# A change to a kernel

A Trainium2 kernel in Tile for eight cores. Each change is traced through the code before it is run; then its result is given, and at the end why.

## The inputs

From the reference program:

~~~python
kernel_name = 'mk_adaln_attn_ffn_d1_seqx_r8_6647e6'
~~~

The reference program's inputs, by name, type and shape, before any split over the cores:

~~~text
x: bfloat16 [4, 256, 128]
fside_Bx1x1024x16_0: bfloat16 [4, 1, 128, 16]
cond_1024: bfloat16 [4, 128]
L0_cond_W: bfloat16 [128, 128]
L0_cond_fc_bias: bfloat16 [128]
L0_attn_Wq: bfloat16 [128, 1024]
L0_attn_Wkv: bfloat16 [128, 2048]
L0_attn_Wo: bfloat16 [1024, 128]
L0_attn_bo: bfloat16 [128]
L0_attn_rel_emb: bfloat16 [129, 64]
L0_cond2_W_z: bfloat16 [128, 128]
L0_cond2_U_z: bfloat16 [128, 128]
L0_cond2_C_z: bfloat16 [128, 128]
L0_cond2_b_z: bfloat16 [128]
L0_cond2_W_r: bfloat16 [128, 128]
L0_cond2_U_r: bfloat16 [128, 128]
L0_cond2_C_r: bfloat16 [128, 128]
L0_cond2_b_r: bfloat16 [128]
L0_cond2_W: bfloat16 [128, 128]
L0_cond2_U: bfloat16 [128, 128]
L0_cond2_C: bfloat16 [128, 128]
L0_cond2_b: bfloat16 [128]
L0_ffn_gate_w: bfloat16 [8, 128]
L0_ffn_w_gate: bfloat16 [8, 64, 128]
L0_ffn_w_up: bfloat16 [8, 64, 128]
L0_ffn_w_down: bfloat16 [8, 128, 64]
~~~

## The kernel

This version passes the check below.

~~~python
import concourse.bass as bass
from concourse import mybir
from contextlib import ExitStack
F32 = mybir.dt.float32
F32R = mybir.dt.float32r
BF = mybir.dt.bfloat16
AF = mybir.ActivationFunctionType
OP = mybir.AluOpType
AX = mybir.AxisListType
PSUM = bass.MemoryType.PSUM
T = 256
NQ = 128
H = 16
SWEEPS = [BF] * 4 + [F32R] * 3 + [F32]
CHUNKS = [(0, 86), (86, 86), (172, 84)]
def input_shard_spec():
    batch = ("core_a", "core_b")
    return {
        "x": (batch, None, None),
        "fside_Bx1x1024x16_0": (batch, None, None, None),
        "cond_1024": (batch, None),
    }
def raw(ap, dt):
    return ap.bitcast(F32) if dt == F32R else ap
def kernel(tc, ins, outs):
    nc = tc.nc
    out = outs[0]
    pid = nc.vector.partition_id()
    par = pid % 2
    batch = pid // 2
    with ExitStack() as es:
        sb = es.enter_context(tc.tile_pool(name="sb", bufs=1))
        wk = es.enter_context(tc.tile_pool(name="wk", bufs=2))
        def col(ap):
            return ap.rearrange("(p o) -> p o", o=1)
        x = ins["x"]
        xt = sb.tile([128, 2, 128], BF, name="xt")
        fs = sb.tile([128, 16], BF, name="fs")
        W = sb.tile([128, 128], BF, name="W")
        cc0 = sb.tile([128, 2], BF, name="cc0")
        Wq = sb.tile([128, 1024], BF, name="Wq")
        Wk = sb.tile([128, 1024], BF, name="Wk")
        rel = sb.tile([128, 2, 64], BF, name="rel")
        Wv = sb.tile([128, 1024], BF, name="Wv")
        Wo = sb.tile([128, 8, 128], BF, name="Wo")
        bo = sb.tile([1, 128], BF, name="bo")
        dummy = sb.tile([1, 1], F32, name="dummy")
        nc.vector.memset(dummy[:], 0.0)
        nc.sync.dma_start(out=fs[:], in_=ins["fside_Bx1x1024x16_0"][0, 0])
        nc.scalar.dma_start(out=W[:], in_=ins["L0_cond_W"][:, :])
        nc.sync.dma_start(out=xt[:], in_=x[0].rearrange("(j p) d -> p j d", p=128))
        nc.scalar.activation(dummy[:], dummy[:], AF.Erf)
        nc.sync.dma_start(out=Wk[:], in_=ins["L0_attn_Wkv"][:, 0:1024])
        nc.scalar.dma_start(out=cc0[:, 0:1], in_=col(ins["L0_cond_fc_bias"][:]))
        nc.sync.dma_start(out=Wq[:], in_=ins["L0_attn_Wq"][:, :])
        nc.scalar.dma_start(out=cc0[:, 1:2], in_=col(ins["cond_1024"][0]))
        nc.sync.dma_start(out=rel[:, 0], in_=ins["L0_attn_rel_emb"][1:129, :])
        nc.sync.dma_start(out=rel[:, 1], in_=ins["L0_attn_rel_emb"][0:128, :])
        nc.sync.dma_start(out=Wv[:], in_=ins["L0_attn_Wkv"][:, 1024:2048])
        nc.sync.dma_start(out=Wo[:], in_=ins["L0_attn_Wo"].rearrange("(k p) d -> p k d", p=128))
        nc.sync.dma_start(out=bo[:], in_=ins["L0_attn_bo"][:].rearrange("(o p) -> o p", o=1))
        Cs = sb.tile([128, 3, 128], BF, name="Cs")
        brow = sb.tile([1, 3, 128], BF, name="brow")
        Ws = sb.tile([128, 3, 128], BF, name="Ws")
        Us = sb.tile([128, 3, 128], BF, name="Us")
        for t, kind in ((Cs, "C"), (Ws, "W"), (Us, "U")):
            for i, suffix in enumerate(["_z", "", "_r"]):
                nc.sync.dma_start(out=t[:, i], in_=ins["L0_cond2_" + kind + suffix][:, :])
        for i, suffix in enumerate(["_z", "", "_r"]):
            nc.sync.dma_start(out=brow[:, i], in_=ins["L0_cond2_b" + suffix][:].rearrange("(o p) -> o p", o=1))
        gate = sb.tile([8, 128], BF, name="gate")
        nc.sync.dma_start(out=gate[:], in_=ins["L0_ffn_gate_w"][:, :])
        wg = sb.tile([128, 4, 128], BF, name="wg")
        nc.sync.dma_start(out=wg[:], in_=ins["L0_ffn_w_gate"].rearrange("(k e) i d -> (e i) k d", e=2))
        wu = sb.tile([128, 4, 128], BF, name="wu")
        nc.sync.dma_start(out=wu[:], in_=ins["L0_ffn_w_up"].rearrange("(k e) i d -> (e i) k d", e=2))
        wd = sb.tile([128, 8, 64], BF, name="wd")
        nc.sync.dma_start(out=wd[:], in_=ins["L0_ffn_w_down"].rearrange("e d i -> d e i"))
        zero = sb.tile([128, 512], BF, name="zero")
        ident = sb.tile([128, 128], BF, name="ident")
        identf = sb.tile([128, 128], F32, name="identf")
        anti = sb.tile([128, 128], BF, name="anti")
        onerow = sb.tile([128, 256], BF, name="onerow")
        gbr = sb.tile([128, 3, 128], BF, name="gbr")
        hbs = []
        for i, dt in enumerate(SWEEPS + [F32]):
            hbs.append(sb.tile([128, T + 2], dt, name=f"hb{i}"))
        v2 = sb.tile([128, 2, H, 130], F32R, name="v2")
        mine = sb.tile([128, 2, NQ], BF, name="mine")
        seen = sb.tile([128, 9], F32, name="seen")
        wgT = sb.tile([128, 512], BF, name="wgT")
        wuT = sb.tile([128, 512], BF, name="wuT")
        wdT = sb.tile([128, 4, 128], BF, name="wdT")
        gateT = sb.tile([128, 8], F32, name="gateT")
        order = tc.manual_schedule(engines={mybir.EngineType.PE, mybir.EngineType.Activation,
                                            mybir.EngineType.DVE, mybir.EngineType.Pool})
        pa = es.enter_context(tc.tile_pool(name="pa", bufs=6, space=PSUM))
        def pt(cols=512, rows=128):
            return pa.tile([128, 512], F32, name="b", tag="b")[:rows, :cols]
        def pl(cols=512):
            return pa.tile([128, 512], F32, name="l", tag="l", bufs=2)[:, :cols]
        with order:
            nc.vector.memset(zero[:], 0.0)
            nc.vector.tensor_copy(mine[:, 0, 0:1], zero[:, bass.ds(par, 1)])
            nc.vector.tensor_copy(mine[:, 0, 0:1], zero[:, bass.ds(1 - par, 1)])
            nc.gpsimd.memset(ident[:], 0.0)
            nc.gpsimd.affine_select(out=ident[:], in_=ident[:], compare_op=OP.not_equal, fill=1.0,
                                    base=0, pattern=[[-1, 128]], channel_multiplier=1)
            nc.gpsimd.memset(anti[:], 0.0)
            nc.gpsimd.affine_select(out=anti[:], in_=anti[:], compare_op=OP.not_equal, fill=1.0,
                                    base=-127, pattern=[[1, 128]], channel_multiplier=1)
            nc.gpsimd.memset(onerow[:], 1.0)
            nc.gpsimd.memset(gbr[:], 0.0)
            nc.gpsimd.memset(seen[:, 0:1], 0.0)
            def warm(n, cols=128):
                idle = pl()
                for i in range(n):
                    nc.tensor.matmul(idle[:, 0:cols], lhsT=zero[:, 0:128], rhs=zero[:, 0:cols], start=True, stop=True)
            warm(6, 512)
            pf_ = pt(128, 16)
            nc.tensor.matmul(pf_, lhsT=fs[:], rhs=ident[:], start=True, stop=True)
            fsT = sb.tile([16, 128], BF, name="fsT")
            nc.vector.tensor_copy(fsT[:], pf_)
            fsTs = sb.tile([16, 128], BF, name="fsTs")
            nc.vector.tensor_scalar(fsTs[:], pf_, 1.0 / 2048.0, None, op0=OP.mult)
            xT = sb.tile([128, T], BF, name="xT")
            p = pt(256)
            for j in range(2):
                nc.tensor.matmul(p[:, j * 128:(j + 1) * 128], lhsT=xt[:, j], rhs=ident[:], start=True, stop=True)
            warm(2)
            pA = pt(128)
            nc.tensor.matmul(pA, lhsT=W[:], rhs=ident[:], start=True, stop=False)
            nc.tensor.matmul(pA, lhsT=fsT[:], rhs=fsTs[:], start=False, stop=True)
            nc.scalar.copy(xT[:], p)
            A2 = sb.tile([128, 2, 128], BF, name="A2")
            nc.vector.tensor_copy(A2[:, 0], pA)
            nc.vector.tensor_tensor(A2[:, 1], pA, A2[:, 0], op=OP.subtract)
            yb = sb.tile([128, 2], F32, name="yb")
            nc.vector.tensor_tensor(yb[:, 0:1], cc0[:, 0:1], cc0[:, 1:2], op=OP.add)
            nc.vector.tensor_scalar(yb[:, 1:2], yb[:, 0:1], 0.5 ** 0.5, None, op0=OP.mult)
            warm(8)
            py, py2 = pt(T), pt(T)
            for q in (py, py2):
                nc.tensor.matmul(q, lhsT=A2[:, 0], rhs=xT[:], start=True, stop=False)
                nc.tensor.matmul(q, lhsT=A2[:, 1], rhs=xT[:], start=False, stop=True)
            Wqd = sb.tile([128, H, 2, 64], BF, name="Wqd")
            nc.gpsimd.tensor_copy(Wqd[:, :, 0], Wq[:].rearrange("p (h d) -> p h d", h=H))
            nc.vector.tensor_copy(Wqd[:, :, 1], Wq[:].rearrange("p (h d) -> p h d", h=H))
            wkT = sb.tile([128, H, 128], BF, name="wkT")
            wkp = []
            for g in range(4):
                p = pt()
                for i in range(4):
                    h = g * 4 + i
                    for a in range(2):
                        nc.tensor.matmul(p[a * 64:(a + 1) * 64, i * 128:(i + 1) * 128],
                                         lhsT=Wk[:, h * 64:(h + 1) * 64], rhs=ident[:], start=True, stop=True)
                wkp.append(p)
            wide = sb.tile([128, 450], BF, name="wide")
            ext = sb.tile([128, 448], BF, name="ext")
            xq = sb.tile([128, NQ], BF, name="xq")
            pw = pt(129)
            for a in range(2):
                nc.tensor.matmul(pw[a * 64:(a + 1) * 64, 0:128], lhsT=rel[:, 0], rhs=anti[:], start=True, stop=True)
                nc.tensor.matmul(pw[a * 64:(a + 1) * 64, 128:129], lhsT=rel[:, 1], rhs=ident[:, 0:1], start=True, stop=True)
            erf = sb.tile([128, T], F32, name="erf")
            nc.scalar.activation(erf[:], py, AF.Erf, bias=yb[:, 1:2], scale=0.5 ** 0.5)
            yh = sb.tile([128, T], F32, name="yh")
            nc.vector.tensor_scalar(yh[:], py2, yb[:, 0:1], 0.5, op0=OP.add, op1=OP.mult)
            nc.scalar.copy(wide[:, 191:320], pw[:, 0:129])
            c = sb.tile([128, T], F32, name="c")
            nc.vector.scalar_tensor_tensor(c[:], erf[:], 1.0, yh[:], op0=OP.add, op1=OP.mult)
            cT = sb.tile([128, 2, T], BF, name="cT")
            cq = sb.tile([128, 2, NQ], BF, name="cq")
            own = c[:].rearrange("p (n a) -> p n a", a=2)[:, :, bass.ds(par, 1)]
            nc.scalar.copy(cT[:, 0], c[:])
            nc.vector.tensor_copy(cq[:, 0].unsqueeze(2), own)
            nc.vector.tensor_tensor(cq[:, 1].unsqueeze(2), own, cq[:, 0].unsqueeze(2), op=OP.subtract)
            nc.gpsimd.tensor_tensor(cT[:, 1], c[:], cT[:, 0], op=OP.subtract)
            qs = sb.tile([128, H, NQ], BF, name="qs")
            gT = sb.tile([128, 2, H, NQ], BF, name="gT")
            def query_mm(g, cq):
                p = pt()
                for i in range(4):
                    w = Wqd[:, g * 4 + i].rearrange("p a d -> p (a d)")
                    o = p[:, i * 128:(i + 1) * 128]
                    nc.tensor.matmul(o, lhsT=w, rhs=cq[:, 0], start=True, stop=False)
                    nc.tensor.matmul(o, lhsT=w, rhs=cq[:, 1], start=False, stop=True)
                return p
            def query_out(g, p):
                dst = qs[:, g * 4:(g + 1) * 4].rearrange("p h n -> p (h n)")
                nc.scalar.copy(dst, p)
                nc.vector.tensor_tensor(dst[64:128], p[64:128], dst[64:128], op=OP.subtract)
            def g_mm(g):
                p = pt()
                for i in range(4):
                    h = g * 4 + i
                    nc.tensor.matmul(p[:, i * 128:(i + 1) * 128], lhsT=wkT[:, h], rhs=qs[:, h], start=True, stop=True)
                return p
            def g_out(g, p):
                hi = gT[:, 0, g * 4:(g + 1) * 4].rearrange("p h n -> p (h n)")
                lo = gT[:, 1, g * 4:(g + 1) * 4].rearrange("p h n -> p (h n)")
                nc.scalar.copy(hi, p)
                nc.vector.tensor_tensor(lo, p, hi, op=OP.subtract)
            def v_mm(j, g):
                p = pl()
                for s in range(2):
                    nc.tensor.matmul(p, lhsT=cT[:, s, j * 128:(j + 1) * 128],
                                     rhs=Wv[:, g * 512:(g + 1) * 512], start=(s == 0), stop=(s == 1))
                return p
            def v_out(j, g, p):
                pv = p.rearrange("p (h d) -> p h d", h=8)
                hi = v2[:, j, g * 8:(g + 1) * 8, 0:64]
                nc.scalar.copy(hi, pv)
                nc.vector.tensor_tensor(v2[:, j, g * 8:(g + 1) * 8, 64:128], pv, hi.bitcast(F32), op=OP.subtract)
            P = sb.tile([128, 2, H, NQ], F32R, name="P")
            def scores(b, j, ext):
                s = pt()
                sv = s.rearrange("p (h n) -> p h n", h=H)
                cols = slice(b * 32, (b + 1) * 32)
                if (b, j) in ((0, 1), (3, 0)):
                    o = 320 if j else 0
                    nc.tensor.matmul(s, lhsT=ext[:, o:o + 128], rhs=qs[:, :, cols],
                                     start=True, stop=False, skip_group_check=True)
                else:
                    for n in range(32):
                        i = b * 32 + n
                        o = 254 - 2 * i + 128 * j
                        nc.tensor.matmul(sv[:, :, n], lhsT=ext[:, o:o + 128], rhs=qs[:, :, i],
                                         start=(n == 0), stop=False, skip_group_check=True)
                for k in range(2):
                    nc.tensor.matmul(s, lhsT=cT[:, k, j * 128:(j + 1) * 128], rhs=gT[:, 0, :, cols],
                                     start=False, stop=False, skip_group_check=True)
                nc.tensor.matmul(s, lhsT=cT[:, 0, j * 128:(j + 1) * 128], rhs=gT[:, 1, :, cols],
                                 start=False, stop=True, skip_group_check=True)
                return sv
            qp = [query_mm(g, cq) for g in range(4)]
            for g in range(4):
                wk_copy = nc.scalar.copy if g % 2 else nc.vector.tensor_copy
                wk_copy(wkT[:, g * 4:(g + 1) * 4].rearrange("p h d -> p (h d)"), wkp[g])
            vp0 = v_mm(0, 0)
            for g in range(4):
                query_out(g, qp[g])
            nc.gpsimd.tensor_copy(wide[:, 0:191], wide[:, 191:192].to_broadcast([128, 191]))
            nc.gpsimd.tensor_copy(wide[:, 320:450], wide[:, 319:320].to_broadcast([128, 130]))
            nc.gpsimd.memset(v2[:, :, :, 128:129].bitcast(F32), 1.0)
            nc.gpsimd.memset(v2[:, :, :, 129:130].bitcast(F32), 0.0)
            for i, dt in enumerate(SWEEPS + [F32]):
                nc.gpsimd.memset(raw(hbs[i][:, 0:1], dt), 0.0)
            gp = [g_mm(g) for g in range(3)]
            vp1 = v_mm(0, 1)
            gp.append(g_mm(3))
            nc.vector.tensor_copy(ext[:], wide[:, bass.ds(1 - par, 448)])
            for g in range(4):
                g_out(g, gp[g])
            nc.vector.tensor_copy(xq[:].unsqueeze(2), xT[:].rearrange("p (n a) -> p n a", a=2)[:, :, bass.ds(par, 1)])
            nc.gpsimd.tensor_copy(identf[:], ident[:])
            v_out(0, 0, vp0)
            v_out(0, 1, vp1)
            vps = {}
            for n, (b, j) in enumerate([(b, j) for b in range(4) for j in range(2)]):
                sv = scores(b, j, ext)
                if n in (0, 7):
                    vps[n] = v_mm(1, n // 7)
                nc.scalar.activation(P[:, j, :, b * 32:(b + 1) * 32], sv, AF.Exp, scale=0.125)
                if n == 1:
                    v_out(1, 0, vps[0])
            v_out(1, 1, vps[7])
            oT = sb.tile([128, 2, 8, 128], BF, name="oT")
            o_n = sb.tile([128, 2, H, 64], BF, name="o_n")
            rec = sb.tile([128, H], F32, name="rec")
            def av_mm(g, P):
                p = pt(260)
                for i in range(2):
                    h = g * 2 + i
                    for j in range(2):
                        nc.tensor.matmul(p[:, i * 130:(i + 1) * 130], lhsT=P[:, j, h], rhs=v2[:, j, h],
                                         start=(j == 0), stop=(j == 1))
                pv = p.rearrange("p (h d) -> p h d", h=2)
                r = rec[:, g * 2:(g + 1) * 2]
                lo = wk.tile([128, 2, 64], F32, name="lo", bufs=4)
                nc.scalar.copy(lo[:], pv[:, :, 64:128])
                nc.vector.reciprocal(r.unsqueeze(2), pv[:, :, 128:129])
                t = wk.tile([128, 2, 64], F32, name="t", bufs=4)
                nc.vector.tensor_tensor(t[:], pv[:, :, 0:64], lo[:], op=OP.add)
                f = wk.tile([128, 2, 64], F32, name="o_f", bufs=4)
                nc.vector.tensor_tensor(f[:], t[:], r.unsqueeze(2).to_broadcast([128, 2, 64]), op=OP.mult)
                return f
            def av_split(g, f):
                o = o_n[:, :, g * 2:(g + 1) * 2]
                nc.scalar.copy(o[:, 0], f[:])
                (nc.vector if g == 7 else nc.gpsimd).tensor_tensor(o[:, 1], f[:], o[:, 0], op=OP.subtract)
            def flip_mm(k):
                p = pt(256)
                for s in range(2):
                    nc.tensor.matmul(p[:, s * 128:(s + 1) * 128],
                                     lhsT=o_n[:, s, 2 * k:2 * k + 2].rearrange("p h d -> p (h d)"),
                                     rhs=ident[:], start=True, stop=True)
                return p
            def flip_out(k, p):
                flip_copy = nc.vector.tensor_copy if k % 2 else nc.scalar.copy
                flip_copy(oT[:, :, k], p.rearrange("p (s n) -> p s n", s=2))
            def project(k, px):
                for s in range(2):
                    nc.tensor.matmul(px, lhsT=Wo[:, k], rhs=oT[:, s, k], start=False, stop=(k == 7 and s == 1),
                                     skip_group_check=True)
            def output(P, xq, hi, lo, own):
                px = pl(128)
                later = {}
                nc.tensor.matmul(px, lhsT=bo[:], rhs=onerow[0:1, 0:128], start=True, stop=False, skip_group_check=True)
                nc.tensor.matmul(px, lhsT=ident[:], rhs=xq, start=False, stop=False, skip_group_check=True)
                f, fl = {}, {}
                for g in range(8 + 6):
                    if g < 8:
                        f[g] = av_mm(g, P)
                    if 0 <= g - 1 < 8:
                        av_split(g - 1, f[g - 1])
                    if own and g == 7:
                        p = later["gb"] = pl(384)
                        nc.tensor.matmul(p[0:1], lhsT=cc0[:, 1:2], rhs=Cs[:].rearrange("p g e -> p (g e)"), start=True, stop=False)
                        nc.tensor.matmul(p[0:1], lhsT=onerow[0:1, 0:1], rhs=brow[:].rearrange("p g e -> p (g e)"), start=False, stop=True)
                    if own and g in (10, 11, 12):
                        p = later[g] = pt()
                        for k in range(4):
                            w = (wg[:, k], wu[:, k], wd[:, 2 * k:2 * k + 2].rearrange("p e i -> p (e i)"))[g - 10]
                            nc.tensor.matmul(p[:, k * 128:(k + 1) * 128], lhsT=w, rhs=ident[:], start=True, stop=True)
                    if 0 <= g - 4 < 8:
                        fl[g - 4] = flip_mm(g - 4)
                        flip_out(g - 4, fl[g - 4])
                    if 0 <= g - 6 < 8:
                        project(g - 6, px)
                nc.scalar.copy(hi, px)
                nc.vector.tensor_tensor(lo, px, hi, op=OP.subtract)
                return later
            later = output(P, xq[:], mine[:, 0], mine[:, 1], True)
            pv = later["gb"][0:1].rearrange("p (g e) -> p g e", g=3)
            nc.scalar.copy(gbr[0:1], pv)
            nc.vector.tensor_tensor(gbr[32:33], pv, gbr[0:1], op=OP.subtract)
            nc.scalar.activation(dummy[:], dummy[:], AF.Sigmoid)
            nc.vector.tensor_copy(wgT[:], later[10])
            nc.scalar.copy(wuT[:], later[11])
            p8 = pt(8)
            nc.tensor.matmul(p8, lhsT=gate[:], rhs=ident[0:8, 0:8], start=True, stop=True)
            nc.vector.tensor_copy(gateT[:], p8)
            nc.vector.tensor_copy(wdT[:].rearrange("p k d -> p (k d)"), later[12])
            U = {BF: Us}
            for dt in (F32R, F32):
                U[dt] = sb.tile([128, 3, 128], dt, name="U" + str(dt))
                nc.gpsimd.tensor_copy(U[dt][:], Us[:])
            warm(14, 256)
            def gate_banks(ci, n):
                zr, hc = pt(), pt()
                full[ci] = zr
                terms_zr.setdefault(ci, zr[:, 0:2 * n].rearrange("p (g t) -> p g t", g=2))
                return zr[:, 0:n], hc[:, 0:n], zr[:, n:2 * n]
            def bias_terms(outs, n):
                for g, o in enumerate(outs):
                    nc.tensor.matmul(o, lhsT=gbr[:, g], rhs=onerow[:, 0:n], start=(g < 2), stop=False, skip_group_check=True)
            terms, terms_zr, full = {}, {}, {}
            for ci, (t0, n) in enumerate(CHUNKS):
                terms[ci] = gate_banks(ci, n)
                bias_terms(terms[ci], n)
        every = sb.tile([128, 8, 2 * NQ], BF, name="every")
        with tc.collective(replica_groups=[list(range(8))], shared_outs=[every[:]], sems=1) as cc:
            (recv,) = cc.sems
            cc.remote_dma_broadcast_einops(every[:], mine[:].rearrange("p s n -> p (s n)"), remote_sem=recv,
                                           repeat="R p f -> S p R f")
            cc.wait_inc(recv, 16, acquire=[every[:]])
        order2 = tc.manual_schedule(engines={mybir.EngineType.PE, mybir.EngineType.Activation,
                                             mybir.EngineType.DVE, mybir.EngineType.Pool})
        es2 = es.enter_context(ExitStack())
        es2.enter_context(order2)
        xa = sb.tile([128, 2, T], BF, name="xa")
        xg = sb.tile([128, 2, 3, T], BF, name="xg")
        xpair = every[:].rearrange("p (b a) (s i) -> p b s i a", a=2, s=2)
        hs = sb.tile([128, NQ], F32, name="hs")
        hsb = sb.tile([128, NQ], BF, name="hsb")
        rs = {}
        def step(ci, it, banks, between):
            t0, n = CHUNKS[ci]
            pz, ph, pr = banks
            last = it == len(SWEEPS) - 1
            ndt = F32 if last else SWEEPS[it + 1]
            hn = hbs[it + 1]
            a = wk.tile([128, 128], F32, name="a", tag=f"a{ci}")
            nc.scalar.activation(a[:, 0:n], pz, AF.Sigmoid, scale=-1.0)
            hh = wk.tile([128, 128], F32, name="hh", tag=f"hh{ci}")
            nc.scalar.activation(hh[:, 0:n], ph, AF.Tanh)
            if not last:
                r = wk.tile([128, 128], BF if ndt == BF else F32, name="r", tag=f"r{ndt == BF}{ci}")
                nc.scalar.activation(r[:, 0:n], pr, AF.Sigmoid)
                rs[ci] = r[:, 0:n]
            d = wk.tile([128, 128], F32, name="d", tag=f"d{ci}")
            nc.vector.scalar_tensor_tensor(d[:, 0:n], a[:, 0:n], -1.0, hh[:, 0:n], op0=OP.add, op1=OP.mult)
            between()
            nc.vector.tensor_tensor_scan(hn[:, 1 + t0:1 + t0 + n], a[:, 0:n], d[:, 0:n],
                                         raw(hn[:, t0:t0 + 1], ndt) if t0 else 0.0,
                                         op0=OP.mult, op1=OP.subtract)
            if last:
                own = slice(t0 // 2, (t0 + n) // 2)
                nc.vector.tensor_copy(hs[:, own].unsqueeze(2),
                                      hn[:, 1 + t0:1 + t0 + n].rearrange("p (n a) -> p n a", a=2)[:, :, bass.ds(par, 1)])
                nc.scalar.copy(hsb[:, own], hs[:, own])
        def seed(ci, dt):
            t0, n = CHUNKS[ci]
            banks = gate_banks(ci, n)
            for g, o in enumerate(banks):
                for s in range(1 if dt == BF else 2):
                    nc.tensor.matmul(o, lhsT=ident[:], rhs=xg[:, s, g, t0:t0 + n],
                                     start=(g < 2 and s == 0), stop=False, skip_group_check=True)
            return banks
        def input_terms(ci, banks):
            t0, n = CHUNKS[ci]
            for g, o in enumerate(banks):
                for s in range(2):
                    nc.tensor.matmul(o, lhsT=Ws[:, g], rhs=xa[:, s, t0:t0 + n],
                                     start=False, stop=(s == 1), skip_group_check=True)
        for ci, (t0, n) in enumerate(CHUNKS):
            i = slice(t0 // 2, (t0 + n) // 2)
            for a in range(2):
                nc.vector.tensor_copy(xa[:, :, t0:t0 + n].rearrange("p s (i a) -> p s i a", a=2)[:, :, :, a].unsqueeze(1),
                                      xpair[:, bass.ds(batch, 1), :, i, a])
        for ci, (t0, n) in enumerate(CHUNKS):
            input_terms(ci, terms[ci])
        seeds = {}
        for ci, (t0, n) in enumerate(CHUNKS):
            pz, ph, pr = terms[ci]
            step(ci, -1, terms[ci], lambda: None)
            nc.scalar.copy(xg[:, 0, 0::2, t0:t0 + n], terms_zr[ci])
            nc.scalar.copy(xg[:, 0, 1, t0:t0 + n], ph)
            seeds[ci] = seed(ci, BF)
        again = {}
        def recompute(ci):
            t0, n = CHUNKS[ci]
            p = pl()
            again[ci] = [p[:, g * n:(g + 1) * n] for g in range(3)]
            for g, o in enumerate(again[ci]):
                nc.tensor.matmul(o, lhsT=gbr[:, g], rhs=onerow[:, 0:n], start=(g == 0), stop=False, skip_group_check=True)
            input_terms(ci, again[ci])
        def residue(u):
            ci, g = divmod(u, 3)
            t = slice(CHUNKS[ci][0], sum(CHUNKS[ci]))
            nc.vector.tensor_tensor(xg[:, 1, g, t], again[ci][g], xg[:, 0, g, t], op=OP.subtract)
        recompute(0)
        recompute(1)
        NC = len(CHUNKS)
        for u in range(len(SWEEPS) * NC):
            it, ci = divmod(u, NC)
            t0, n = CHUNKS[ci]
            dt = SWEEPS[it]
            last = it == len(SWEEPS) - 1
            pz, ph, pr = seeds[ci]
            hp = hbs[it][:, t0:t0 + n]
            rh = wk.tile([128, 128], dt, name="rh" + str(dt), tag=f"rh{dt}{ci}")
            nc.gpsimd.tensor_tensor(rh[:, 0:n], rs[ci], raw(hp, dt), op=OP.mult)
            nc.tensor.matmul(pz, lhsT=U[dt][:, 0], rhs=hp, start=False, stop=True, skip_group_check=True)
            if not last:
                nc.tensor.matmul(pr, lhsT=U[dt][:, 2], rhs=hp, start=False, stop=True, skip_group_check=True)
            nc.tensor.matmul(ph, lhsT=U[dt][:, 1], rhs=rh[:, 0:n], start=False, stop=True, skip_group_check=True)
            if NC <= u + 1 < len(SWEEPS) * NC:
                seeds[(u + 1) % NC] = seed((u + 1) % NC, SWEEPS[(u + 1) // NC])
            if u == 4:
                recompute(2)
            elif dt == BF:
                nc.tensor.matmul(full[(u + 1) % NC][:, 256:512], lhsT=zero[:, 0:128], rhs=zero[:, 0:256],
                                 start=False, stop=True, skip_group_check=True)
            step(ci, it, (pz, ph, pr), (lambda: residue(u)) if u < 9 else (lambda: None))
        lg = pl(8)
        nc.tensor.matmul(lg, lhsT=hs[:], rhs=gateT[:], start=True, stop=True)
        po = pl(128)
        for s in range(2):
            nc.tensor.matmul(po, lhsT=mine[:, s], rhs=ident[:], start=(s == 0), stop=False, skip_group_check=True)
        pU, pG, pG2 = pt(), pt(), pt()
        pT = [pt(256), pt(256)]
        nc.tensor.matmul(pU[:], lhsT=hsb[:], rhs=wuT[:], start=True, stop=True)
        nc.tensor.matmul(pG[:], lhsT=hsb[:], rhs=wgT[:], start=True, stop=True)
        nc.tensor.matmul(pG2[:], lhsT=hsb[:], rhs=wgT[:], start=True, stop=True)
        top = sb.tile([128, 1], F32, name="top")
        nc.vector.tensor_reduce(top[:], lg, axis=AX.X, op=OP.max)
        rw = sb.tile([128, 1], F32, name="rw")
        nc.scalar.activation(rw[:], top[:], AF.Sigmoid)
        rw2 = sb.tile([128, 1], F32, name="rw2")
        nc.gpsimd.tensor_tensor(rw2[:], rw[:], rw[:], op=OP.mult)
        mask = sb.tile([128, 8], F32, name="mask")
        nc.vector.tensor_scalar(mask[:], lg, top[:], None, op0=OP.is_equal)
        nc.vector.tensor_tensor_scan(seen[:, 1:9], mask[:], mask[:], 0.0, op0=OP.max, op1=OP.max)
        one = sb.tile([128, 8], BF, name="one")
        nc.vector.tensor_tensor(one[:], seen[:, 1:9], seen[:, 0:8], op=OP.subtract)
        sg = sb.tile([128, 8, 64], BF, name="sg")
        um = sb.tile([128, 8, 64], BF, name="um")
        gu = sb.tile([128, 8, 64], BF, name="gu")
        act = sb.tile([128, 8, 64], BF, name="act")
        aT = sb.tile([128, 4, 128], BF, name="aT")
        pGv, pG2v = [q.rearrange("p (e i) -> p e i", e=8) for q in (pG, pG2)]
        nc.scalar.activation(sg[:], pGv, AF.Sigmoid, scale=rw[:])
        nc.vector.tensor_tensor(um[:], pU.rearrange("p (e i) -> p e i", e=8), one[:].unsqueeze(2).to_broadcast([128, 8, 64]), op=OP.mult)
        for k in range(2):
            e = slice(4 * k, 4 * k + 4)
            nc.vector.scalar_tensor_tensor(gu[:, e], pG2v[:, e], rw2[:], um[:, e], op0=OP.mult, op1=OP.mult)
        for k in range(2):
            e = slice(4 * k, 4 * k + 4)
            nc.vector.tensor_tensor(act[:, e], gu[:, e], sg[:, e], op=OP.mult)
            for i in range(2):
                q = 2 * k + i
                nc.tensor.matmul(pT[k][:, i * 128:(i + 1) * 128], lhsT=act[:, 2 * q:2 * q + 2].rearrange("p e i -> p (e i)"),
                                 rhs=ident[:], start=True, stop=True)
            nc.scalar.copy(aT[:, 2 * k:2 * k + 2].rearrange("p k n -> p (k n)"), pT[k])
        for k in range(4):
            nc.tensor.matmul(po, lhsT=aT[:, k], rhs=wdT[:, k], start=False, stop=(k == 3), skip_group_check=True)
        y = sb.tile([128, 128], BF, name="y")
        nc.vector.tensor_copy(y[:], po)
        es2.close()
        ally = sb.tile([128, 8, 128], BF, name="ally")
        with tc.collective(replica_groups=[list(range(8))], shared_outs=[ally[:]], sems=1) as cc:
            (recv,) = cc.sems
            cc.remote_dma_broadcast_einops(ally[:], y[:], remote_sem=recv, repeat="R p f -> S p R f")
            cc.wait_inc(recv, 16, acquire=[ally[:]])
        of = out.rearrange("b (n a) d -> n b a d", a=2)
        av = ally[:].rearrange("p (b a) d -> p b a d", a=2)
        nc.sync.dma_start(out=of[:, 0:2], in_=av[:, 0:2])
        nc.scalar.dma_start(out=of[:, 2:4], in_=av[:, 2:4])
~~~

## The check

Each version is built for the chip and then run in the instruction-level simulator with its race detector on. The run must end, and the outputs must be finite and agree with the reference within bounds. A version can fail by a data race, a semaphore race, a deadlock, NaN or inf, wrong values, a read of memory that it has not written, or a refusal by the build. The simulator fills memory that was never written with NaN and refuses most reads of bytes that still belong to an earlier tile. Tile gives a tile its slot at its first write; tiles of one tag take their slots in the order in which the code first writes them, while other ready work may be reordered; a deadlock over slots is found when the kernel is built. The race detector takes semaphore waits and drains, with what follows from them, as order. Queue order serves between TensorE's matmuls and transposes, except in the row-tile case below; on another engine it does not order a compute instruction's write after an earlier compute instruction's read, whatever the distance. It also counts as data races, when nothing orders them, two engines on one PSUM bank and 32-partition quadrant, reads included; two matmuls from different row tiles of one tiling mode into one bank and quadrant; and two Pool instructions in which different Q7 cores both read or both write the same 16 partitions, the cores being counted from each operand's start partition. A wait on an engine's compute instruction covers its earlier compute instructions. Most reads of SBUF or PSUM bytes last written under another tensor's name are refused, padding included.

## Change 1, to the kernel above

~~~diff
--- before.py
+++ after.py
@@ -12,6 +12,7 @@
 NQ = 128
 H = 16
 SWEEPS = [BF] * 4 + [F32R] * 3 + [F32]
+LIMIT = 2.0 ** -20
 CHUNKS = [(0, 86), (86, 86), (172, 84)]
 def input_shard_spec():
     batch = ("core_a", "core_b")
@@ -86,7 +87,9 @@
         for i, dt in enumerate(SWEEPS + [F32]):
             hbs.append(sb.tile([128, T + 2], dt, name=f"hb{i}"))
         v2 = sb.tile([128, 2, H, 130], F32R, name="v2")
-        mine = sb.tile([128, 2, NQ], BF, name="mine")
+        msg = sb.tile([128, 2 * NQ + H], BF, name="msg")
+        mine = msg[:, 0:2 * NQ].rearrange("p (s n) -> p s n", s=2)
+        ones = sb.tile([128, 1], BF, name="ones")
         seen = sb.tile([128, 9], F32, name="seen")
         wgT = sb.tile([128, 512], BF, name="wgT")
         wuT = sb.tile([128, 512], BF, name="wuT")
@@ -110,6 +113,7 @@
             nc.gpsimd.affine_select(out=anti[:], in_=anti[:], compare_op=OP.not_equal, fill=1.0,
                                     base=-127, pattern=[[1, 128]], channel_multiplier=1)
             nc.gpsimd.memset(onerow[:], 1.0)
+            nc.gpsimd.memset(ones[:], 1.0)
             nc.gpsimd.memset(gbr[:], 0.0)
             nc.gpsimd.memset(seen[:, 0:1], 0.0)
             def warm(n, cols=128):
@@ -319,6 +323,10 @@
                         p = later["gb"] = pl(384)
                         nc.tensor.matmul(p[0:1], lhsT=cc0[:, 1:2], rhs=Cs[:].rearrange("p g e -> p (g e)"), start=True, stop=False)
                         nc.tensor.matmul(p[0:1], lhsT=onerow[0:1, 0:1], rhs=brow[:].rearrange("p g e -> p (g e)"), start=False, stop=True)
+                    if own and g == 9:
+                        safe = sb.tile([128, H], F32, name="safe")
+                        nc.gpsimd.tensor_scalar(safe[:], rec[:], 1e-30, 1e20, op0=OP.max, op1=OP.min)
+                        nc.vector.tensor_tensor(msg[:, 2 * NQ:], safe[:], rec[:], op=OP.not_equal)
                     if own and g in (10, 11, 12):
                         p = later[g] = pt()
                         for k in range(4):
@@ -360,10 +368,10 @@
             for ci, (t0, n) in enumerate(CHUNKS):
                 terms[ci] = gate_banks(ci, n)
                 bias_terms(terms[ci], n)
-        every = sb.tile([128, 8, 2 * NQ], BF, name="every")
+        every = sb.tile([128, 8, 2 * NQ + H], BF, name="every")
         with tc.collective(replica_groups=[list(range(8))], shared_outs=[every[:]], sems=1) as cc:
             (recv,) = cc.sems
-            cc.remote_dma_broadcast_einops(every[:], mine[:].rearrange("p s n -> p (s n)"), remote_sem=recv,
+            cc.remote_dma_broadcast_einops(every[:], msg[:], remote_sem=recv,
                                            repeat="R p f -> S p R f")
             cc.wait_inc(recv, 16, acquire=[every[:]])
         order2 = tc.manual_schedule(engines={mybir.EngineType.PE, mybir.EngineType.Activation,
@@ -372,7 +380,7 @@
         es2.enter_context(order2)
         xa = sb.tile([128, 2, T], BF, name="xa")
         xg = sb.tile([128, 2, 3, T], BF, name="xg")
-        xpair = every[:].rearrange("p (b a) (s i) -> p b s i a", a=2, s=2)
+        xpair = every[:, :, 0:2 * NQ].rearrange("p (b a) (s i) -> p b s i a", a=2, s=2)
         hs = sb.tile([128, NQ], F32, name="hs")
         hsb = sb.tile([128, NQ], BF, name="hsb")
         rs = {}
@@ -465,51 +473,121 @@
                 nc.tensor.matmul(full[(u + 1) % NC][:, 256:512], lhsT=zero[:, 0:128], rhs=zero[:, 0:256],
                                  start=False, stop=True, skip_group_check=True)
             step(ci, it, (pz, ph, pr), (lambda: residue(u)) if u < 9 else (lambda: None))
-        lg = pl(8)
-        nc.tensor.matmul(lg, lhsT=hs[:], rhs=gateT[:], start=True, stop=True)
-        po = pl(128)
-        for s in range(2):
-            nc.tensor.matmul(po, lhsT=mine[:, s], rhs=ident[:], start=(s == 0), stop=False, skip_group_check=True)
-        pU, pG, pG2 = pt(), pt(), pt()
-        pT = [pt(256), pt(256)]
-        nc.tensor.matmul(pU[:], lhsT=hsb[:], rhs=wuT[:], start=True, stop=True)
-        nc.tensor.matmul(pG[:], lhsT=hsb[:], rhs=wgT[:], start=True, stop=True)
-        nc.tensor.matmul(pG2[:], lhsT=hsb[:], rhs=wgT[:], start=True, stop=True)
-        top = sb.tile([128, 1], F32, name="top")
-        nc.vector.tensor_reduce(top[:], lg, axis=AX.X, op=OP.max)
-        rw = sb.tile([128, 1], F32, name="rw")
-        nc.scalar.activation(rw[:], top[:], AF.Sigmoid)
-        rw2 = sb.tile([128, 1], F32, name="rw2")
-        nc.gpsimd.tensor_tensor(rw2[:], rw[:], rw[:], op=OP.mult)
-        mask = sb.tile([128, 8], F32, name="mask")
-        nc.vector.tensor_scalar(mask[:], lg, top[:], None, op0=OP.is_equal)
-        nc.vector.tensor_tensor_scan(seen[:, 1:9], mask[:], mask[:], 0.0, op0=OP.max, op1=OP.max)
-        one = sb.tile([128, 8], BF, name="one")
-        nc.vector.tensor_tensor(one[:], seen[:, 1:9], seen[:, 0:8], op=OP.subtract)
-        sg = sb.tile([128, 8, 64], BF, name="sg")
-        um = sb.tile([128, 8, 64], BF, name="um")
-        gu = sb.tile([128, 8, 64], BF, name="gu")
-        act = sb.tile([128, 8, 64], BF, name="act")
-        aT = sb.tile([128, 4, 128], BF, name="aT")
-        pGv, pG2v = [q.rearrange("p (e i) -> p e i", e=8) for q in (pG, pG2)]
-        nc.scalar.activation(sg[:], pGv, AF.Sigmoid, scale=rw[:])
-        nc.vector.tensor_tensor(um[:], pU.rearrange("p (e i) -> p e i", e=8), one[:].unsqueeze(2).to_broadcast([128, 8, 64]), op=OP.mult)
-        for k in range(2):
-            e = slice(4 * k, 4 * k + 4)
-            nc.vector.scalar_tensor_tensor(gu[:, e], pG2v[:, e], rw2[:], um[:, e], op0=OP.mult, op1=OP.mult)
-        for k in range(2):
-            e = slice(4 * k, 4 * k + 4)
-            nc.vector.tensor_tensor(act[:, e], gu[:, e], sg[:, e], op=OP.mult)
-            for i in range(2):
-                q = 2 * k + i
-                nc.tensor.matmul(pT[k][:, i * 128:(i + 1) * 128], lhsT=act[:, 2 * q:2 * q + 2].rearrange("p e i -> p (e i)"),
-                                 rhs=ident[:], start=True, stop=True)
-            nc.scalar.copy(aT[:, 2 * k:2 * k + 2].rearrange("p k n -> p (k n)"), pT[k])
-        for k in range(4):
-            nc.tensor.matmul(po, lhsT=aT[:, k], rhs=wdT[:, k], start=False, stop=(k == 3), skip_group_check=True)
         y = sb.tile([128, 128], BF, name="y")
-        nc.vector.tensor_copy(y[:], po)
+        def experts(aside):
+            lg = pl(8)
+            nc.tensor.matmul(lg, lhsT=hs[:], rhs=gateT[:], start=True, stop=True)
+            po = pl(128)
+            for s in range(2):
+                nc.tensor.matmul(po, lhsT=mine[:, s], rhs=ident[:], start=(s == 0), stop=False, skip_group_check=True)
+            pU, pG, pG2 = pt(), pt(), pt()
+            pT = [pt(256), pt(256)]
+            nc.tensor.matmul(pU[:], lhsT=hsb[:], rhs=wuT[:], start=True, stop=True)
+            nc.tensor.matmul(pG[:], lhsT=hsb[:], rhs=wgT[:], start=True, stop=True)
+            nc.tensor.matmul(pG2[:], lhsT=hsb[:], rhs=wgT[:], start=True, stop=True)
+            top = sb.tile([128, 1], F32, name="top")
+            nc.vector.tensor_reduce(top[:], lg, axis=AX.X, op=OP.max)
+            rw = sb.tile([128, 1], F32, name="rw")
+            nc.scalar.activation(rw[:], top[:], AF.Sigmoid)
+            rw2 = sb.tile([128, 1], F32, name="rw2")
+            nc.gpsimd.tensor_tensor(rw2[:], rw[:], rw[:], op=OP.mult)
+            mask = sb.tile([128, 8], F32, name="mask")
+            nc.vector.tensor_scalar(mask[:], lg, top[:], None, op0=OP.is_equal)
+            nc.vector.tensor_tensor_scan(seen[:, 1:9], mask[:], mask[:], 0.0, op0=OP.max, op1=OP.max)
+            one = sb.tile([128, 8], BF, name="one")
+            nc.vector.tensor_tensor(one[:], seen[:, 1:9], seen[:, 0:8], op=OP.subtract)
+            sg = sb.tile([128, 8, 64], BF, name="sg")
+            um = sb.tile([128, 8, 64], BF, name="um")
+            gu = sb.tile([128, 8, 64], BF, name="gu")
+            act = sb.tile([128, 8, 64], BF, name="act")
+            aT = sb.tile([128, 4, 128], BF, name="aT")
+            pGv, pG2v = [q.rearrange("p (e i) -> p e i", e=8) for q in (pG, pG2)]
+            nc.scalar.activation(sg[:], pGv, AF.Sigmoid, scale=rw[:])
+            aside()
+            nc.vector.tensor_tensor(um[:], pU.rearrange("p (e i) -> p e i", e=8), one[:].unsqueeze(2).to_broadcast([128, 8, 64]), op=OP.mult)
+            for k in range(2):
+                e = slice(4 * k, 4 * k + 4)
+                nc.vector.scalar_tensor_tensor(gu[:, e], pG2v[:, e], rw2[:], um[:, e], op0=OP.mult, op1=OP.mult)
+            for k in range(2):
+                e = slice(4 * k, 4 * k + 4)
+                nc.vector.tensor_tensor(act[:, e], gu[:, e], sg[:, e], op=OP.mult)
+                for i in range(2):
+                    q = 2 * k + i
+                    nc.tensor.matmul(pT[k][:, i * 128:(i + 1) * 128], lhsT=act[:, 2 * q:2 * q + 2].rearrange("p e i -> p (e i)"),
+                                     rhs=ident[:], start=True, stop=True)
+                nc.scalar.copy(aT[:, 2 * k:2 * k + 2].rearrange("p k n -> p (k n)"), pT[k])
+            for k in range(4):
+                nc.tensor.matmul(po, lhsT=aT[:, k], rhs=wdT[:, k], start=False, stop=(k == 3), skip_group_check=True)
+            nc.vector.tensor_copy(y[:], po)
+        flag = sb.tile([1, 1], mybir.dt.int32, name="flag")
+        def checks():
+            moved = sb.tile([128, T], F32, name="moved")
+            nc.gpsimd.tensor_tensor(moved[:], hbs[-1][:, 1:1 + T], raw(hbs[-2][:, 1:1 + T], SWEEPS[-1]), op=OP.subtract)
+            ss = sb.tile([128, 1], F32, name="ss")
+            nc.scalar.activation(moved[:], moved[:], AF.Square, accum_out=ss[:])
+            bad = sb.tile([128, 1], BF, name="bad")
+            nc.gpsimd.tensor_scalar(bad[:], ss[:], LIMIT, 1.0, op0=OP.is_lt, op1=OP.not_equal)
+            count = pt(8 * H + 1)
+            nc.tensor.matmul(count[0:1, 0:8 * H], lhsT=ones[:], rhs=every[:, :, 2 * NQ:], start=True, stop=True)
+            nc.tensor.matmul(count[0:1, 8 * H:], lhsT=ones[:], rhs=bad[:], start=True, stop=True)
+            total = sb.tile([1, 1], F32, name="total")
+            nc.scalar.activation(count[0:1], count[0:1], AF.Identity, accum_out=total[:])
+            nc.scalar.copy(flag[:], total[:])
+        experts(checks)
         es2.close()
+        again_ = nc.values_load(flag[0:1, 0:1], min_val=0, max_val=4096)
+        with tc.If(again_ > 0):
+            cp = sb.tile([128, 2, NQ], BF, name="cp")
+            neg = sb.tile([128, H], F32, name="neg")
+            for a in range(2):
+                nc.vector.tensor_copy(cp[:], cT[:].rearrange("p s (n a) -> p s n a", a=2)[:, :, :, a])
+                nc.vector.tensor_copy(xq[:].unsqueeze(2), xT[:].rearrange("p (n a) -> p n a", a=2)[:, :, a:a + 1])
+                for g in range(4):
+                    query_out(g, query_mm(g, cp))
+                for g in range(4):
+                    g_out(g, g_mm(g))
+                for b in range(4):
+                    for j in range(2):
+                        nc.scalar.copy(raw(P[:, j, :, b * 32:(b + 1) * 32], F32R), scores(b, j, wide[:, 1 - a:449 - a]))
+                for h in range(H):
+                    p = pt(256)
+                    for j in range(2):
+                        nc.tensor.matmul(p[:, j * 128:(j + 1) * 128], lhsT=raw(P[:, j, h], F32R), rhs=identf[:], start=True, stop=True)
+                    e = wk.tile([128, 256], F32, name="e")
+                    nc.vector.tensor_copy(e[:], p)
+                    nc.vector.tensor_reduce(neg[:, h:h + 1], e[:], axis=AX.X, op=OP.max)
+                    nc.vector.tensor_scalar(neg[:, h:h + 1], neg[:, h:h + 1], -0.125, None, op0=OP.mult)
+                    nc.scalar.activation(e[:], e[:], AF.Exp, bias=neg[:, h:h + 1], scale=0.125)
+                    p = pt(256)
+                    for j in range(2):
+                        nc.tensor.matmul(p[:, j * 128:(j + 1) * 128], lhsT=e[:, j * 128:(j + 1) * 128], rhs=identf[:], start=True, stop=True)
+                    nc.vector.tensor_copy(P[:, :, h], p.rearrange("p (j n) -> p j n", j=2))
+                both = xa[:].rearrange("p s (n a) -> p s n a", a=2)
+                output(P, xq[:], both[:, 0, :, a], both[:, 1, :, a], False)
+            nc.vector.tensor_copy(mine.unsqueeze(3), xa[:].rearrange("p s (n a) -> p s n a", a=2)[:, :, :, bass.ds(par, 1)])
+            xf = sb.tile([128, 3, T], F32, name="xf")
+            h = hbs[-1]
+            for g in range(3):
+                p = pt(T)
+                nc.tensor.matmul(p, lhsT=gbr[:, g], rhs=onerow[:, 0:T], start=True, stop=False)
+                for k in range(2):
+                    nc.tensor.matmul(p, lhsT=Ws[:, g], rhs=xa[:, k], start=False, stop=(k == 1))
+                nc.vector.tensor_copy(xf[:, g], p)
+            nc.vector.memset(h[:], 0.0)
+            with tc.For_i(0, T, 1):
+                f = sb.tile([128, 3, T], F32, name="f")
+                for g, func, scale in ((0, AF.Sigmoid, -1.0), (2, AF.Sigmoid, 1.0), (1, AF.Tanh, 1.0)):
+                    if g == 1:
+                        nc.vector.tensor_tensor(f[:, 2], f[:, 2], h[:, 0:T], op=OP.mult)
+                    p = pt(T)
+                    nc.tensor.matmul(p, lhsT=U[F32][:, g], rhs=f[:, 2] if g == 1 else h[:, 0:T], start=True, stop=True)
+                    nc.vector.tensor_tensor(f[:, g], p, xf[:, g], op=OP.add)
+                    nc.scalar.activation(f[:, g], f[:, g], func, scale=scale)
+                nc.vector.scalar_tensor_tensor(f[:, 1], f[:, 0], -1.0, f[:, 1], op0=OP.add, op1=OP.mult)
+                nc.vector.tensor_tensor_scan(h[:, 1:1 + T], f[:, 0], f[:, 1], 0.0, op0=OP.mult, op1=OP.subtract)
+            nc.vector.tensor_copy(hs[:].unsqueeze(2), h[:, 1:1 + T].rearrange("p (n a) -> p n a", a=2)[:, :, bass.ds(par, 1)])
+            nc.scalar.copy(hsb[:], hs[:])
+            experts(lambda: None)
         ally = sb.tile([128, 8, 128], BF, name="ally")
         with tc.collective(replica_groups=[list(range(8))], shared_outs=[ally[:]], sems=1) as cc:
             (recv,) = cc.sems
~~~

### Trace

1. The hunks in order.
 - Adds `LIMIT = 2.0 ** -20`.
 - Replaces tile `mine` by `msg` [128, 272] BF, with `mine` a [128,2,128] view of columns 0 to 255; adds `ones` [128,1] BF.
 - Pool memset of `ones`.
 - At `g == 9`, `safe` on Pool and a compare on Vector into `msg[:, 256:272]`.
 - `every` grows to [128,8,272]; the broadcast sends `msg[:]`.
 - `xpair` is cut to the first 256 columns.
 - The tail becomes `experts(aside)`; `checks` adds `moved`, `ss`, `bad`, `count` (tag `b`), `total`, `flag`; then `values_load`, `tc.If` and a fallback with `cp`, `neg`, `e`, `xf`, `f`, a `For_i` and a second `experts`.

2. `msg`: is every broadcast byte written first? `output(P, xq[:], mine[:, 0], mine[:, 1], True)` ends with `nc.scalar.copy(hi, px)` and a Vector subtract into `lo`, filling columns 0 to 255. Columns 256 to 271 come from `nc.vector.tensor_tensor(msg[:, 2 * NQ:], safe[:], rec[:], op=OP.not_equal)`. `rec` has 16 columns, two per `av_mm`; g=0 writes 0:2, g=3 writes 6:8, g=7 writes 14:16, all before g=9. All 272 columns exist under the one name `msg`. `mine` is an AP, and every remaining use (`mine[:, 0, 0:1]`, `mine[:, s]`, `mine.unsqueeze(3)`) suits an AP. No `mine[:]` tile call is needed.

3. `safe` reads SBUF only, so Pool is legal. For ordinary sums, `rec` lies between 1e-30 and 1e20, so the compare gives 0. Vector then waits on Pool once; Pool has earlier `av_split` work needing Vector's `f`, already issued at g=7 or before (g=7's split itself runs on Vector at g=8). No cycle.

4. The broadcast: source [128,272], destination [128,8,272]; the einops pattern has f=272 on both sides. `every[:, :, 0:2 * NQ]` regroups as (b a)=8 and (s i)=256, which keeps a row step of 272 for the core axis. The values copied into `xa` are the same as before.

5. PSUM in the first `experts`. Tag `b` has six slots. First writes: pU, pG, pG2, then `count` inside `aside()`, then pT[0], pT[1]. That is six at most. Do the last sweep's six banks (zr and hc for three chunks) all free? `step` reads pz and ph in the last sweep, and its ACT reads precede the tail on ACT with no dependence on the tail. Tag `l`: lg and po are the two slots; the three `recompute` banks end with `residue(8)`. The slots close.

6. Is there a wait cycle through the manual order? Pool: rw2, moved, bad. ACT: rw, sg, Square, Identity, `flag` copy, then aT copies. PE: count's two matmuls, then the pT matmuls. Square needs `moved` (Pool); `bad` needs `ss` (ACT); the second count matmul needs `bad`; Identity needs count. Pool's `moved` needs only `hbs[8]` and `hbs[7]`. Each arrow points to something written earlier in the code. Acyclic.

7. Contents of `checks`. `hbs[-1]` is index 8, written at it=7; `hbs[-2]` is index 7, dtype F32, written at it=6 with `ndt = SWEEPS[7] = F32`. Both have columns 1 to 256 filled by the scans of 86+86+84=256. `ss` is a fp32 accumulator. `bad` is (ss < LIMIT) != 1, thus 0 when converged. `count[0:1, 0:128]` takes rhs [128,8,16], 128 columns, and column 128 takes `bad`: 129 = 8*16+1. Each matmul starts with its own columns, so the bits cleared by the second start do not hurt the first data: the Trainium skill's PSUM page says `first_mm` clears bits, not data.

8. `nc.scalar.activation(count[0:1], count[0:1], AF.Identity, accum_out=total[:])` writes PSUM in fp32, which that page allows ScalarE. All 129 words read are written. `flag` is int32, written by ACT from total. `values_load` reads one written word.

9. Range: `max_val=4096`, yet the count could reach 8*16*128+128 = 16512. Is the bound met? Only when softmax sums are broken; on drawn inputs step 3 gives zero flags, and `bad` adds at most 128. Within range.

10. Which branch runs depends on convergence after eight sweeps, not derivable here; so the fallback must also be right. `cp[:]` is [128,2,128] from cT columns of parity a. `wide[:, 1 - a:449 - a]` is 448 wide, equal to `ext` with par=a. `query_mm`, `g_mm` and `scores` reuse Wqd, wkT, cT, all untouched since. `scores` is copied as F32 into P's bytes, same tensor name.

11. The softmax loop: h=0, 7, 15 alike. p = P block transposed, [query, 256 keys], fp32 by fp32 `identf` (written earlier by Pool). The max along X, times -0.125, is the Exp bias with scale 0.125: exponents are at most 0. The return transpose gives [key, (j n)], copied to `P[:, :, h]` as F32R, which `av_mm` pairs with F32R `v2`. Dtypes match.

12. `output(..., both[:, 0, :, a], both[:, 1, :, a], False)`: hi is [128,128] with step 2, BF, in SBUF. `own` False skips `gb`, the weight flips and the `safe` block. Tag `l` holds only px. `xa` is complete after a=0 and a=1. Overwriting `xa` here is after its last sweep reader.

13. Recurrence: `h[:]` is zeroed, then 256 passes. Pass 1 with h=0: a=sigmoid(-z), r, then `f[:, 2]` times h, tanh, d=(a-1)*hh, scan h=a*h-d, which is the same formula as `step`. Each pass fixes at least one more time column, so pass 256 covers column 256. `f[:, 2]` is written (g=2) before its multiply (g=1). All operands are fp32 with `U[F32]`.

14. Registers: `par` lives on Vector; both uses in the branch are `nc.vector`. Tags: the second `experts` reuses bufs=1 tags whose first tiles have no reader left. In the automatic order, `b` tiles are taken and read one after another, so six slots do not lock. `y` exists outside the branch, so either path leaves it written before the second collective, which lies outside the `If`; cores may branch differently without losing a partner.

15. Python names: `h`, `e`, `f` and `a` are rebound at kernel level, but the helpers bind their own locals. SBUF growth is about 10 KiB on a load near 120 KiB; far from 208.

16. Weighing: the riskiest new access is the load of `flag` on several engines feeding `tc.If`; its bytes are closed by `nc.scalar.copy(flag[:], total[:])`, and Tile owns the waits. Next is the fallback's size at build, where no illegal operand was found. No fault stands, so the forecast is a pass, with the remaining doubt on the build of the branch with its nested loop.

Verdict before the run: it passes the check (chance of passing: 77 in 100).

### Result

The version was refused by the build.

~~~text
AssertionError: tensor_scalar on nc.gpsimd: op0=is_lt and op1=not_equal must each be one of bypass, add, subtract, mult, max, min, is_equal, is_gt, is_ge, is_le, is_lt, the Pool engine's TENSOR_SCALAR op set (neuron-cc: NCC_IXCG966 "Instruction engine check failed (Pool)"; a bit-vector op pair is a Vector-engine-only form there, NCC_IBIR766). not_equal and the bit-vector ops run on nc.vector.tensor_scalar; divide, pow, mod and abs_max on neither engine's tensor_scalar
~~~

## Trying a fix

The message refuses a `tensor_scalar` on `nc.gpsimd` with `op0=is_lt` and `op1=not_equal`. The first is in the printed Pool set, the second is not. That pair stands in one line that the change added, the write of `bad` in `checks`; step 7 worked out its value without asking whether Pool has the op. The added Pool line for `safe` uses `max` and `min`, both in the set, and the compare of `safe` with `rec` already runs on Vector. A repair must supply 0 for `ss` below `LIMIT` and 1 otherwise, NaN included. `is_lt` gives 1 or 0, so comparing it with 0.0 by `is_equal` gives exactly that inversion. Turning the first op into `is_ge` would let NaN through, and moving the line to Vector would change that engine's queue.

~~~diff
--- before.py
+++ after.py
@@ -527,5 +527,5 @@
             nc.scalar.activation(moved[:], moved[:], AF.Square, accum_out=ss[:])
             bad = sb.tile([128, 1], BF, name="bad")
-            nc.gpsimd.tensor_scalar(bad[:], ss[:], LIMIT, 1.0, op0=OP.is_lt, op1=OP.not_equal)
+            nc.gpsimd.tensor_scalar(bad[:], ss[:], LIMIT, 0.0, op0=OP.is_lt, op1=OP.is_equal)
             count = pt(8 * H + 1)
             nc.tensor.matmul(count[0:1, 0:8 * H], lhsT=ones[:], rhs=every[:, :, 2 * NQ:], start=True, stop=True)
~~~

Both ops of `bad` are now in the set that the message prints, and its values are unchanged: 1 becomes 0, 0 becomes 1. Engine, operands, tiles and waits stay as they were, so the line adds no race and no space. The remaining risk is a second fault that this refusal hid, since it came before the `tc.If` branch was traced: the nested `For_i`, the rewrite of `mine` after the broadcast, or the load of `flag`. That doubt is moderate, and a pass is likelier. Chance of passing: 72 in 100.

The patched version was refused by the build.

~~~text
[INTERNAL_ERROR] [NCC_INLA001] Unhandled exception with message: === BIR verification failed ===
Reason: Instruction output is consumed by FP32r matmult I-656 but is not rounded to FP32r
Instruction: I-1678
Opcode: TensorCopy
Instruction Source: (TensorCopy: I-1678)Source Kernel "test_kernel:timed_kernel"File "kernel.py",line 551
~~~

### A second try, on top of the first

The first fault is gone: the build takes `bad`, and one that it hid now shows. The message says that instruction I-1678, a TensorCopy at line 551, feeds FP32r matmult I-656 without rounding. Counted from the last hunk's start at 473, line 551 is `nc.scalar.copy(raw(P[...], F32R), scores(...))`. `raw` turns that output into F32, while `P` is F32R and is an operand of the matmuls with `v2` in `av_mm`, likely I-656. That `P[:, :, h]` is rewritten with rounding before the fallback's own `av_mm` did not spare the line. A repair can keep full fp32 scores out of every tensor that an F32R matmul reads. Rounding the scores instead would cost precision before the Exp, so a separate F32 tile `S` holds them, and the flip reads `S`. The later copy into `P` already writes F32R.

~~~diff
--- before.py
+++ after.py
@@ -540,4 +540,5 @@
             cp = sb.tile([128, 2, NQ], BF, name="cp")
             neg = sb.tile([128, H], F32, name="neg")
+            S = sb.tile([128, 2, H, NQ], F32, name="S")
             for a in range(2):
                 nc.vector.tensor_copy(cp[:], cT[:].rearrange("p s (n a) -> p s n a", a=2)[:, :, :, a])
@@ -549,9 +550,9 @@
                 for b in range(4):
                     for j in range(2):
-                        nc.scalar.copy(raw(P[:, j, :, b * 32:(b + 1) * 32], F32R), scores(b, j, wide[:, 1 - a:449 - a]))
+                        nc.scalar.copy(S[:, j, :, b * 32:(b + 1) * 32], scores(b, j, wide[:, 1 - a:449 - a]))
                 for h in range(H):
                     p = pt(256)
                     for j in range(2):
-                        nc.tensor.matmul(p[:, j * 128:(j + 1) * 128], lhsT=raw(P[:, j, h], F32R), rhs=identf[:], start=True, stop=True)
+                        nc.tensor.matmul(p[:, j * 128:(j + 1) * 128], lhsT=S[:, j, h], rhs=identf[:], start=True, stop=True)
                     e = wk.tile([128, 256], F32, name="e")
                     nc.vector.tensor_copy(e[:], p)
~~~

After the patch the fallback writes `P` only through `nc.vector.tensor_copy(P[:, :, h], ...)`, whose output is F32R, so no unrounded write remains there. `S` takes 2 * 16 * 128 * 4 bytes, 16 KiB a partition; on step 15's estimate of about 130 KiB that stays under 208. All of `S` is written before the flips read it. The remaining doubt is a later fault in the loop or in the simulator run, and it weighs less than the cure. Chance of passing: 77 in 100.

The patched version passed the check.

The first run shows only that the build takes the new `bad`; the second, not run on a chip, passes with both patches. That cures both refusals and adds no order. Whether the run took the `tc.If` branch is not shown. `S` gives up 16 KiB a partition; the "about 130 KiB" it was added to is nearer 154, so about 170, under 208. Computing `bad` on Vector was another place.

## Why change 1 failed

Two rules decide the case, and both come from the messages. The build holds each op of a Pool `tensor_scalar` to a fixed list. It also wants a copy or another computing instruction whose output an FP32r matmul consumes to round that output to FP32r; here the bitcast to F32 on the copy's destination takes that rounding away.

Before the change nothing broke either rule. `not_equal` stood on Pool only as the compare of `affine_select`, another instruction. `P` was written only by the Exp activations, straight into its F32R tile. `raw` and the plain bitcasts served the memsets of 0.0 and 1.0 and reads by other engines, never a copy of computed values into an operand of an F32R matmul.

On a chip. The build refuses this version, so no program exists and nothing reaches a chip.

The trace in hindsight. Step 7 took the decisive expression only as arithmetic: "`bad` is (ss < LIMIT) != 1, thus 0 when converged". Step 3 passed the other new Pool `tensor_scalar` with "reads SBUF only, so Pool is legal", which tests memory and not the ops; its own ops happen to be allowed.

Step 10 saw the second place, "copied as F32 into P's bytes, same tensor name", but asked only for the name. Step 11's "Dtypes match" weighed the later, rounded copy into `P` and not this one.

Step 15's growth of about 10 KiB is borne out by the new tiles, but its load near 120 KiB is too low: the tiles declared before the change add up to about 144 KiB a partition. With `S` the patched version comes to about 170, which still fits in 208. Step 9's largest count, 16512, is right and exceeds `max_val=4096`; the step closed it on the drawn inputs only, and no run shows what the load does above its bound.

Step 16's "no illegal operand was found" was false of the fallback, where the copy into `P` stands, and its "No fault stands" was false of `checks` as well.

To carry over. When a change adds a Pool `tensor_scalar`, check `op0` and `op1` each against the ops that instruction accepts on Pool, besides the memory of its operands. `not_equal` in a Pool `affine_select` or on Vector says nothing about it. When a copy or another computing instruction writes an F32R tile through an F32 view, look for F32R matmuls that read the tile, in the whole kernel; give full fp32 values a tile of their own.
